# A change to a kernel

A Trainium2 kernel in raw Bass. Each change is traced through the code before it is run; then its result is given, and at the end why.

## The inputs

From the reference program:

~~~python
kernel_name = 'mk_decoder_postln_d1_seqx_r4_6f8ad3'
~~~

The reference program's inputs, by name, type and shape:

~~~text
x: float32 [1, 2048, 256]
ctx_1024: float32 [1, 1601, 256]
mask_Bx1x1xS2_bf1: bool [1, 1, 1, 1601]
L0_attn_qkv_w: float32 [768, 256]
L0_attn_proj_w: float32 [256, 256]
L0_attn_proj_b: float32 [256]
L0_attn_slopes: float32 [16]
L0_xattn_Wq: float32 [256, 256]
L0_xattn_Wk: float32 [256, 256]
L0_xattn_Wv: float32 [256, 256]
L0_xattn_Wo: float32 [256, 256]
L0_ffn_router_w: float32 [8, 256]
L0_ffn_w1: float32 [8, 1024, 256]
L0_ffn_b1: float32 [8, 1024]
L0_ffn_w2: float32 [8, 256, 1024]
L0_ffn_b2: float32 [8, 256]
~~~

## The kernel

This version passes the check below. Parts that the changes do not touch are left out, as marked.

~~~python
from contextlib import ExitStack
import concourse.bass as bass
from concourse import mybir
import numpy as np
ALU = mybir.AluOpType
ACT = mybir.ActivationFunctionType
AX = mybir.AxisListType
F32 = mybir.dt.float32
F32R = mybir.dt.float32r
BF16 = mybir.dt.bfloat16
U8 = mybir.dt.uint8
I32 = mybir.dt.int32
P = 128
N = 2048
C = 256
CT = C // P
H = 16
D = C // H
NX = 1601
NXP = -(-NX // P) * P
TT = N // P
QB = 512
NQB = N // QB
E = 8
F = 1024
FT = F // P
SB = 128
HB2 = SB // P
NTILES = 2 * N // SB + E - 1
NSLOT = NTILES * SB
NBLK = NSLOT // P
STEPS = N // SB
PER = FT * C
HEADS_OF_F = 4
HB_TILE = FT // HEADS_OF_F
WBUF = 3
ROWS = N + P
XSLOTS = 4
ROUND = 12582912.0
PARTS = 3
MASK_ROW = 12
S0 = 13
HL = 2
BIAS_ROWS = 4
PAIR_ROWS = 3 * D
M_ROWS = BIAS_ROWS + PAIR_ROWS
S_ROWS = M_ROWS + HL
HALF = N // 2
SUM_AT = 2
LEAD = 5
WIDE = 4 * (SUM_AT + 1)
RING = 3
PRING = 12
XRING = CT * N // QB
SBANKS = 3
RSLOTS = 2
TABLE = N - P + HALF
XCH = 402
MASKED = -1.0e38
SCALE = float(D) ** -0.5
MAX_BIAS = 8.0
EPS = 1e-5
GT4 = 4
BIASED_BESIDE = 5
NG = TT // GT4
class Plan:
    def __init__(self, nk, chunk, causal, single, vparts, sequences):
        self.nk = nk
        self.single = single
        self.beats = 1 if single else 2
# ... lines 71 to 74 left out
        self.causal = causal
        self.nu = NQB * nk
        self.nb = nk
        self.nm = (4 if single else 2) * TT
        self.prologue = self.fills(0, self.nm, 1) + [("shift", 0, 0, 1, None)] + self.fills(0, self.first(LEAD), 2)
    def first(self, slot):
        return self.nm * slot // self.nb
    def fills(self, first, end, ahead, swap=0):
        order = sorted(range(first, end), key=lambda n: n ^ swap)
        edge = {0: "first"} if first == 0 else {}
        if end == self.nm:
            edge[len(order) - 1] = "last"
        if self.single:
            return [("max", n // 8 + TT // 2 * (n // 2 % 2), n // 4 % 2 * 2 + n % 2, ahead, edge.get(i)) for i, n in enumerate(order)]
        return [("max", n // 4 + TT // 2 * (n % 2), n // 2 % 2, ahead, edge.get(i)) for i, n in enumerate(order)]
    def sequence(self, b):
        return self.sequences[self.first((b + LEAD) % self.nb + 1) - self.first((b + LEAD) % self.nb)].split()
    def order(self, b):
        if self.causal:
            last = b // 4
            return (last, 2, 3, 1 - last) if last < 2 else (last, 0, 1, 5 - last)
        if self.first((b + LEAD) % self.nb + 1) - self.first((b + LEAD) % self.nb) == 4:
            kinds = (1, 1, 0, 0)
        else:
            kinds = (1, 0, 0, 1)
        lead = self.first((b + LEAD) % self.nb) // 2 % 2
        free = [[0, 1], [2, 3]]
        return tuple(free[(kind + lead) % 2].pop(0) for kind in kinds)
    def ring_items(self, b, h):
        whole = isinstance(h, int)
        items = []
        slot = b + LEAD
        swap = 1 if self.causal and b < self.nb // 2 else 0
        if slot < self.nb:
            if not (whole and h + 1 >= H):
                items += self.fills(self.first(slot), self.first(slot + 1), 1, swap)
        elif not (whole and h + 2 >= H):
            slot -= self.nb
            items += self.fills(self.first(slot), self.first(slot + 1), 2, swap)
        if b == self.nb - LEAD and not (whole and h + 1 >= H):
            items.append(("shift", 0, 0, 1, None))
        if b == SUM_AT and not (whole and h == 0):
            items.append(("sum", 0, 0, -1, None))
        return items
    def head_items(self, h):
        return [i for b in range(self.nb) for i in self.ring_items(b, h)]
    def ring_before(self, h):
        if isinstance(h, int):
            return len(self.prologue) + sum(len(self.head_items(g)) for g in range(h))
        each = len(self.head_items(1))
        return h * each + (self.ring_before(1) - each)
    def static_before(self, h, c):
        return self.ring_before(h)
    def shift_end(self, h):
        if isinstance(h, int) and h == 0:
            return self.nm + 1
        before = h - 1
        items = self.head_items(before if isinstance(before, int) else 1)
        at = [i[0] for i in items].index("shift")
        return self.ring_before(before) + at + 1
    def max_end(self, h):
        if isinstance(h, int) and h == 0:
            return self.nm
        before = h - 1
        items = self.head_items(before if isinstance(before, int) else 1)
        at = [i[0] == "max" and i[3] == 1 for i in items]
        return self.ring_before(before) + len(at) - at[::-1].index(True)
SELF = Plan(TT, QB, True, False, 1, {2: "m S0 m S1 m S2 m V0 m S3"})
CROSS = Plan(NXP // P, XCH, False, True, 1, {4: "S0 m m S1 S2 m V0 S3 m", 5: "S0 m S1 m m S2 m S3 m V0"})
def layer(nc, x, xT, ctxT, mask, wqkvT, wrotT, wpT, bp, slopes, xwqT, xwkT, xwvT, xwoT, rT, w1T, b1T, w2T, b2,
          cosT, sinT, constQ, constQX, constKL, constK0, ones3, ident, identb, dist, distT, sel, pick, out):
    with ExitStack() as ctx:
        def sb(name, shape, dt=F32):
            return ctx.enter_context(nc.sbuf_tensor(name, shape, dt))
        def ps(name, shape, dt=F32):
            return ctx.enter_context(nc.psum_tensor(name, shape, dt))
        def sem(name):
            return ctx.enter_context(nc.semaphore(name))
        X = sb("X", [P, TT, C])
        AT = sb("AT", [P, TT, C])
        XT = sb("XT", [P, CT, N])
# ... lines 156 to 167 left out
        persistent, sb = sb, lambda name, shape, dt=F32: attention_memory.enter_context(nc.sbuf_tensor(name, shape, dt))
        attention_memory = ExitStack()
        VAf = sb("VA", [P, TT * C])
        VA = VAf[:, :].rearrange("p (t c) -> p t c", c=C)
        CXf = sb("CX", [P, CT * NXP])
        CX = CXf[:, :].rearrange("p (k n) -> p k n", k=CT)
# ... lines 174 to 179 left out
        VX = sb("VX", [P, NXP // P, C])
        oper = sb("oper", [P, RING * (HALF + N)], F32R)
        QO = oper[:, 0:RING * HALF].rearrange("p (r n) -> p r n", r=RING)
        KO = oper[:, RING * HALF:].rearrange("p (r n) -> p r n", r=RING)
        VS = sb("VS", [P, RING, TT, 2 * D])
# ... lines 185 to 190 left out
        PT = [flatXT[:, i * QB:(i + 1) * QB] for i in range(XRING)] + [late[:, i, :] for i in range(PRING - XRING)]
        QF = late[:, 0:3, :]
        ATT = late[:, :, :].rearrange("p (b k) n -> p b k n", b=2)
        scratch = late[:, 3, :]
        DB = sb("DB", [P, RING, P])
# ... lines 196 to 203 left out
        OS = sb("OS", [P, QB])
# ... lines 205 to 216 left out
        CM = sb("CM", [P, TT, 4])
        NM = sb("NM", [P, TT])
        zeros = sb("zeros", [P, P])
        SHW = sb("SHW", [P, P])
        MT = sb("MT", [HL * TT, P], F32R)
        RC = sb("RC", [P, 4, 4, 1])
# ... lines 223 to 227 left out
        HID = sb("HID", [P, 2, FT, SB])
        XS = sb("XS", [P, XSLOTS, HB2, C])
        XST = sb("XST", [P, 2, CT, SB])
        YB = sb("YB", [P, HB2, C])
        YS = sb("YS", [P, 2, HB2, C])
# ... lines 233 to 237 left out
        S2 = sb("S2", [P, 2, TT, E])
        rest = sb("rest", [P, TT, E])
        peak = sb("peak", [P, 2, TT])
        first = sb("first", [P, 2, TT])
# ... lines 242 to 275 left out
        OL = flatXT[:, 0:TT * P].bitcast(BF16).rearrange("p (n s) -> p n s", s=P)
        OH = flatXT[:, TT * P:TT * P + TT * NBLK].bitcast(BF16).rearrange("p (n b) -> p n b", b=NBLK)
        OV = flatAT[:, 0:2 * TT * NBLK].bitcast(BF16).rearrange("p (n v b) -> p n v b", v=2, b=NBLK)
        OG = flatAT[:, 2 * TT * NBLK:5 * TT * NBLK].bitcast(BF16).rearrange("p (n v b) -> p n v b", v=3, b=NBLK)
# ... lines 280 to 290 left out
        B = [banks[:, i * QB:(i + 1) * QB] for i in range(8)]
        S = B[0:SBANKS]
        R = [banks[:, (SBANKS + 2 * i) * QB:(SBANKS + 2 * i + 2) * QB] for i in range(RSLOTS)]
        R1 = B[SBANKS:SBANKS + 2 * RSLOTS]
        OA = B[7]
        O = B[6:8]
        qD = nc.dram_tensor("qD", [HL, C, N], F32).ap()
        kD = nc.dram_tensor("kD", [HL, C, N], F32).ap()
        qxD = nc.dram_tensor("qxD", [HL, C, N], F32).ap()
        kxD = nc.dram_tensor("kxD", [HL, C, NXP], F32).ap()
        slD = nc.dram_tensor("slD", [6 * H, N], F32).ap()
        negD = nc.dram_tensor("negD", [1, N], F32).ap()
        xnD = nc.dram_tensor("xnD", [ROWS, C], F32).ap()
        sumD = nc.dram_tensor("sumD", [ROWS, C], F32).ap()
# ... lines 305 to 404 left out
        SA, XA = Att("self"), Att("cross")
        block = ctx.enter_context(nc.Block())
        def items_of(kind, n):
            return [(kind, half, c * n, n) for half in range(CT) for c in range(4)]
        ROPE = items_of("q", QB)[0:4] + items_of("k", QB)[0:4] + items_of("q", QB)[4:] + items_of("k", QB)[4:]
        NOW, BESIDE = 8, 16
# ... lines 411 to 413 left out
        NPREP = len(PREP1)
        NVX = NXP // P
        beside_rope = 2 * (BESIDE - NOW)
        beside_keys = beside_rope + NPREP - BESIDE
        AHEAD = 6
        EARLY = NPREP + 4
        def bank_of(i):
            if i < NPREP:
                return B[2 * (i % 2)]
            return B[6 + i % 2] if i < EARLY else B[i % 2]
        def values_beside(n):
            return [n // 4] if n % 4 == 0 and n // 4 < NVX else []
        def score_bank(plan, u, h, c):
            if h < H - 1 or u < WIDE:
                return S[(c * plan.nu + u) % SBANKS]
            n = (u - WIDE) % (SBANKS + 2 * RSLOTS)
            return R1[n] if n < 2 * RSLOTS else S[(c * plan.nu + WIDE + n - 2 * RSLOTS) % SBANKS]
        def head_steps(engine, body):
            for h in range(H):
                body(h, h % RING, h // RING)
        @block.sync
        def _(sp):
# ... lines 436 to 445 left out
            sp.dma_start(rS[:, :, :], rT.rearrange("(k p) n -> p k n", p=P)).then_inc(s_m, 16)
            def store_parts(items, first):
                for n, (kind, half, c0, w) in enumerate(items):
                    i = first + n
                    sp.wait_ge(s_lo, i + 1)
                    sp.dma_start(dest[kind][:, half * P:(half + 1) * P, c0:c0 + w].rearrange("s r c -> r s c"),
                                 parts[:, i % 3, :, 0:w].bitcast(F32)).then_inc(s_st[i % 3], 16)
            def stored(count):
                for i in range(3):
                    sp.wait_ge(s_st[i], 16 * ((count - i + 2) // 3))
# ... lines 456 to 460 left out
            def attention_loads(A, plan, qsrc, ksrc):
                alibi = A is SA
                QF32, KF32 = QO.bitcast(F32), KO.bitcast(F32)
                def load_queries(h, c):
                    head = bass.ds(h * D, D)
                    ld = A.loaded[c]
                    for g in range(2):
                        q = QF32[64 * g + BIAS_ROWS:64 * g + M_ROWS, c, :]
                        cols = slice(g * HALF, (g + 1) * HALF)
                        sp.dma_start(q[0:2 * D, :], qsrc[0:2, head, cols]).then_inc(ld, 16)
                        sp.dma_start(q[2 * D:3 * D, :], qsrc[0, head, cols]).then_inc(ld, 16)
                def load_keys(h, c):
                    head = bass.ds(h * D, D)
                    ld = A.loaded[c]
                    for g in range(2):
                        k = KF32[64 * g + BIAS_ROWS:64 * g + M_ROWS, c, 0:plan.nk * P]
                        sp.dma_start(k[0:2 * D, :], ksrc[0:1, head, :].to_broadcast([2, D, plan.nk * P])).then_inc(ld, 16)
                        sp.dma_start(k[2 * D:3 * D, :], ksrc[1, head, :]).then_inc(ld, 16)
                        if alibi:
                            sp.dma_start(KF32[64 * g + 1:64 * g + BIAS_ROWS:2, c, :],
                                         slD[bass.ds(h * 6, 6), :][0:4:2, :]).then_inc(ld, 16)
                def place_shift(h, c):
                    if alibi:
                        sp.wait_ge(A.freed, plan.max_end(h))
                        for g in range(2):
                            cols = slice(g * HALF, (g + 1) * HALF)
                            q = QF32[64 * g:64 * g + BIAS_ROWS, c, :]
                            sp.dma_start(q[0:BIAS_ROWS:2, :], slD[bass.ds(h * 6, 6), cols][0:4:2, :]).then_inc(A.shift_loaded, 16)
                            sp.dma_start(q[1:BIAS_ROWS:2, :], negD[:, cols].to_broadcast([2, HALF])).then_inc(A.shift_loaded, 16)
                    sp.wait_ge(A.freed, plan.shift_end(h))
                    for g in range(2):
                        for s in range(HL):
# ... lines 493 to 495 left out
                def place_positions(r):
                    sp.wait_ge(s_clear, r + 1)
                    for g in range(2):
                        sp.dma_start(KF32[64 * g:64 * g + BIAS_ROWS:2, r, :],
                                     posS).then_inc(s_const, 16)
# ... lines 501 to 530 left out
                def step(h, c, turn):
                    whole = isinstance(h, int)
                    if not (whole and (h == 0 or h + 2 >= H)):
                        sp.wait_ge(A.scores, plan.nu * h)
                        load_queries(h + 2, (c + 2) % RING)
                        load_keys(h + 2, (c + 2) % RING)
                    if not (whole and h + 1 >= H):
                        place_shift(h + 1, (c + 1) % RING)
                    if not alibi and whole and h in resident_at:
                        for e in resident_at[h]:
                            load_expert(e)
                head_steps(sp, step)
            def load_expert(e):
                sp.dma_start(W2R[:, e * PER:(e + 1) * PER].rearrange("p (f c) -> p f c", f=FT),
                             w2T[e * F:(e + 1) * F, :].rearrange("(f p) c -> p f c", p=P)).then_inc(s_we, 16)
# ... lines 546 to 548 left out
            sp.dma_start(xwv[:, :, :], xwvT.rearrange("(k p) n -> p k n", p=P)).then_inc(s_c, 16)
            sp.wait_ge(SA.scores, SELF.nu * H)
            sp.wait_ge(s_mask, 2)
            for r in range(RING):
# ... lines 553 to 564 left out
            def expert_of(i):
                return sp.value_load(own[0:1, i:i + 1], min_val=0, max_val=E - 1)
            def load_weights(i, e):
                if i >= WBUF:
                    sp.wait_ge(s_hid, (i - WBUF + 1) * HB_TILE)
                sp.dma_start(W1[:, i % WBUF, :, :],
                             w1T[bass.ds(e * C, C), :].rearrange("(k p) f -> p k f", p=P)).then_inc(s_w1[i % WBUF], 16)
            def load_biases(i, e):
                b = i % 2
                if i >= 2:
                    sp.wait_ge(s_gelu, (i - 1) * HB_TILE)
                sp.dma_start(b1E[:, b, :], b1T[:, bass.ds(e * FT, FT)]).then_inc(s_b1[b], 16)
                if i >= 2:
                    sp.wait_ge(s_yrd, (i - 1) * HB2)
                sp.dma_start(b2E[:, b, :], b2[bass.ds(e, 1), :].to_broadcast([P, C])).then_inc(s_b2[b], 16)
# ... lines 580 to 595 left out
        def _(pool):
# ... lines 597 to 617 left out
            def clear(r):
                pool.tensor_scalar(QO[:, r, :], base[:, 0:HALF], 0.0, None, ALU.mult)
                pool.tensor_scalar(KO[:, r, :], base[:, 0:N], 0.0, 1.0, ALU.mult, ALU.add).then_inc(s_clear, 1)
# ... lines 621 to 635 left out
            def attention(A, plan, V):
# ... lines 637 to 639 left out
                def stage(h, c):
                    if alibi:
                        pool.tensor_tensor(DB[:, c, :], dTS[:, :], sl8[:, bass.ds(h, 1)].to_broadcast([P, P]), ALU.mult)
                    pool.tensor_copy(VS[:, c, 0:nk, 0:D], V[:, 0:nk, bass.ds(h * D, D)]).then_inc(A.v, 1)
                def table(h, c, piece):
                    lo, hi = cuts[piece], cuts[piece + 1]
                    dst = table0 if isinstance(h, int) and h == 0 else tables[c]
                    pool.tensor_tensor(dst[:, lo:hi], base[:, lo:hi], sl8[:, bass.ds(h, 1)].to_broadcast([P, hi - lo]),
                                       ALU.mult).then_inc(A.table, 1)
                def step(h, c, turn):
# ... lines 650 to 657 left out
                    for kt in range(nk):
# ... lines 659 to 671 left out
                        if ahead and kt == 1:
# ... lines 673 to 675 left out
                            pool.wait_ge(A.v, h + 3)
                            pool.wait_ge(A.freed, plan.ring_before(h))
                        elif ahead and 2 <= kt <= 9:
                            pool.sem_inc(s_cue, 1)
# ... lines 680 to 705 left out
            attention(SA, SELF, VA)
            pool.wait_ge(SA.scores, SELF.nu * H)
            for r in range(RING):
                for g in range(2):
# ... lines 710 to 712 left out
            pool.memset(CX[:, :, NX:NXP], 0.0).then_inc(s_zero, 1)
            pool.wait_ge(SA.pv, SELF.nb * H)
            group_scales(0)
            attention(XA, CROSS, VX)
# ... lines 717 to 719 left out
            pool.iota(desc[:, :], pattern=[[-1, E]], base=E, channel_multiplier=0,
                      allow_small_or_imprecise_dtypes=True).then_inc(s_aux, 1)
            pool.wait_ge(s_aux, 2)
            pool.affine_select(lowerF[:, :], ones[:, :], pattern=[[1, P]], compare_op=ALU.is_gt, fill=0.0,
# ... lines 724 to 727 left out
            pool.iota(steps[:, :], pattern=[[SB, STEPS]], base=0, channel_multiplier=0,
                      allow_small_or_imprecise_dtypes=True).then_inc(s_aux, 1)
            pool.iota(count[:, :], pattern=[[1, NTILES]], base=0, channel_multiplier=0,
                      allow_small_or_imprecise_dtypes=True).then_inc(s_aux, 1)
            pool.affine_select(under[:, :, :], ones[:, 0:E * E].rearrange("p (e f) -> p e f", f=E), pattern=[[1, E], [-1, E]],
                               compare_op=ALU.is_gt, fill=0.0, base=0, channel_multiplier=0).then_inc(s_aux, 1)
            pool.iota(seatLo[:, :], pattern=[[1, P]], base=1, channel_multiplier=0,
                      allow_small_or_imprecise_dtypes=True).then_inc(s_aux, 1)
            pool.iota(seatHi[:, :], pattern=[[1, NBLK]], base=0, channel_multiplier=0,
                      allow_small_or_imprecise_dtypes=True).then_inc(s_aux, 1)
            pool.iota(turns[:, :], pattern=[[1, TT]], base=0, channel_multiplier=0,
                      allow_small_or_imprecise_dtypes=True).then_inc(s_aux, 1)
            pool.iota(lane[:, :], pattern=[[1, 1]], base=1, channel_multiplier=1,
                      allow_small_or_imprecise_dtypes=True).then_inc(s_aux, 1)
            pool.iota(spare[:, :], pattern=[[1, 1]], base=N + 1, channel_multiplier=1,
                      allow_small_or_imprecise_dtypes=True).then_inc(s_aux, 1)
            group_scales(1)
            pool.wait_ge(s_same, 1)
# ... lines 746 to 755 left out
            def gather(i):
                for j in range(HB2):
                    blk = i * HB2 + j
                    pool.indirect_dma_start(XS[:, i % XSLOTS, j, :], None, xnD[:, :],
                                            bass.IndirectOffsetOnAxis(ap=owner[:, blk:blk + 1], axis=0)).then_inc(s_xs[i % XSLOTS], 16)
# ... lines 761 to 764 left out
            for i in range(NTILES):
# ... lines 766 to 768 left out
                for j in range(HB2):
# ... lines 770 to 773 left out
                    pool.indirect_dma_start(sumD[:, :], bass.IndirectOffsetOnAxis(ap=owner[:, blk:blk + 1], axis=0),
                                            YS[:, i % 2, j, :], None, compute_op=ALU.add).then_inc(s_add, 16)
            for g in range(TT // 4):
                c = slice(4 * g, 4 * g + 4)
                pool.wait_ge(s_varF, 4 * (g + 1))
                pool.tensor_scalar(varF[:, 0, c], aggF[:, c, 1], EPS, None, ALU.add).then_inc(s_sdF, 1)
                pool.tensor_scalar(varF[:, 1, c], aggF[:, c, 0], -1.0, None, ALU.mult).then_inc(s_sdF, 1)
                pool.wait_ge(s_sdF, 3 * g + 2)
                pool.tensor_tensor(varF[:, 4, c], varF[:, 0, c], inverse_root[:, :].to_broadcast([P, 4]), ALU.pow).then_inc(s_sdF, 1)
# ... lines 783 to 786 left out
        def _(pe):
            def prep(i, part, pair):
# ... lines 789 to 802 left out
                if part == 1 or not rope:
                    mm.then_inc(s_prep, 1)
            def v_proj(src, wt, off, t, i, bank):
                for k in range(CT):
                    mm = pe.matmul(bank[:, 0:C], src[:, k, t * P:(t + 1) * P], wt[:, k, off:off + C],
                                   start=(k == 0), stop=(k == CT - 1))
                mm.then_inc(s_v, 1)
# ... lines 810 to 818 left out
            def beside_maxima(n):
                if n < beside_rope:
                    i = NOW + n // 2
                    prep(i, n % 2, ((B[0], B[1]), (B[2], B[7]))[i % 2])
                elif n < beside_keys:
                    if n == beside_rope:
                        pe.wait_ge(s_prepfree, BESIDE)
                        pe.wait_ge(s_c, 16 * 5)
                        pe.wait_ge(s_zero, 3)
                    i = BESIDE + n - beside_rope
                    prep(i, 0, (B[2 * (i % 2)],))
            def attention(A, plan):
                alibi = A is SA
                nk, ch = plan.nk, plan.chunk
                def ring_item(item, pos, bank, h, c):
                    kind, a, b, ahead, edge = item
                    slot = (R1 if plan.single else R)[bank % plan.slots]
                    if pos >= plan.slots:
                        pe.wait_ge(A.freed, pos + (1 - plan.slots))
                    if kind == "max":
                        c2 = (c + ahead) % RING
                        if edge == "first":
                            pe.wait_ge(A.loaded[c2], loads_due(h, c, ahead))
                        g = a // (TT // 2)
                        col = a % (TT // 2) * P
                        for n in range(plan.beats):
                            k0 = (plan.beats * b + n) * ch
                            mm = pe.matmul(slot[:, n * QB:n * QB + ch], QO[64 * g:64 * g + M_ROWS, c2, col:col + P],
                                           KO[64 * g:64 * g + M_ROWS, c2, k0:k0 + ch], start=True, stop=True)
                            if n + 1 < plan.beats:
                                yield
                        mm.then_inc(A.filled, 1)
                    elif kind == "shift":
                        pe.wait_ge(A.cols, h + 2)
                        pe.transpose(slot[:, 0:P], SHW[:, :], idf[:, :]).then_inc(A.filled, 1)
                    else:
                        pe.wait_ge(A.saved, h + (1 + ahead))
                        for t in range(4):
                            mm = pe.transpose(slot[:, t * P:(t + 1) * P], OS[:, t * P:(t + 1) * P], idf[:, :])
                        mm.then_inc(A.filled, 1)
                    yield
                turn_now = [0]
                def loads_due(h, c, ahead):
                    per = 16 * (10 if alibi else 8)
                    if isinstance(h, int):
                        return per * ((h + ahead) // RING + 1)
                    return (turn_now[0] + ((c + ahead) // RING + 1)) * per
                def scores_bank(u, h, c):
                    if h == H - 1 and WIDE <= u < WIDE + 2 * RSLOTS:
                        pe.wait_ge(A.freed, plan.ring_before(H))
                    elif h == H - 1 and u >= WIDE:
                        pe.wait_ge(A.exps, plan.nu * h + (u + 1 - SBANKS - 2 * RSLOTS))
                    elif not (h == 0 and u < SBANKS):
                        pe.wait_ge(A.exps, plan.nu * h + (u + 1 - SBANKS))
                    return score_bank(plan, u, h, c)
                def scores_unit(b, n, h, c):
                    u = 4 * b + n
                    qb = plan.order(b)[n]
                    bank = scores_bank(u, h, c)
                    if alibi and n == 0:
                        pe.wait_ge(A.zeroed, TT * h + (b + 1))
                    g, q0 = qb // 2, qb % 2 * QB
                    pe.matmul(bank, KO[64 * g:64 * g + S_ROWS, c, b * P:(b + 1) * P], QO[64 * g:64 * g + S_ROWS, c, q0:q0 + QB],
                              start=True, stop=True).then_inc(A.scores, 1)
                def pv_batch(b, h, c, part=0):
                    if part == 0:
# ... lines 885 to 945 left out
            def project_norm(call, A, plan, w):
                pe.wait_ge(A.freed, plan.ring_before(H) + 1)
                b0 = call * NG * CT
                def turn_heads(g):
                    if g:
                        pe.wait_ge(s_att, b0 + CT * g)
                    for k in range(CT):
                        for q in range(GT4):
                            mm = pe.transpose(B[k][:, q * P:(q + 1) * P], AT[:, GT4 * g + q, k * P:(k + 1) * P], idf[:, :])
                        mm.then_inc(s_tr, 1)
                def project(g):
                    pe.wait_ge(s_att, b0 + CT * (g + 1))
                    if g:
                        pe.wait_ge(s_pjr, (call * NG + g) * 2)
                    for q in range(GT4):
                        for k in range(CT):
                            mm = pe.matmul(B[2 + q // 2][:, q % 2 * C:(q % 2 + 1) * C], ATT[:, g % 2, k, q * P:(q + 1) * P],
                                           w[:, k, :], start=(k == 0), stop=(k == CT - 1), skip_group_check=True)
                        if q % 2:
                            mm.then_inc(s_pj, 1)
                def turn_stream(g):
                    pe.wait_ge(s_xn, call * TT + GT4 * (g + 1))
                    if g:
                        pe.wait_ge(s_xts, b0 + CT * g)
                    for k in range(CT):
                        for q in range(GT4):
                            mm = pe.transpose(B[4 + k][:, q * P:(q + 1) * P], X[:, GT4 * g + q, k * P:(k + 1) * P], idf[:, :])
                        mm.then_inc(s_xt, 1)
                def router(g):
                    pe.wait_ge(s_xts, b0 + CT * (g + 1))
                    for t in range(GT4 * g, GT4 * (g + 1)):
                        for k in range(CT):
                            mm = pe.matmul(B[7][:, t * E:(t + 1) * E], XT[:, k, t * P:(t + 1) * P], rS[:, k, :],
                                           start=(k == 0), stop=(k == CT - 1), skip_group_check=True)
                    if g + 1 == NG:
                        mm.then_inc(s_log, 1)
                def read_stream(g):
                    if call:
                        router(g)
                    else:
                        pe.wait_ge(s_xts, b0 + CT * (g + 1))
                        prep(NPREP + g, 0, (bank_of(NPREP + g),))
# ... lines 988 to 1009 left out
            pe.wait_ge(s_zero, 4)
            pe.wait_ge(s_lo, NPREP + len(PREP2))
            pe.wait_ge(s_mrow, 16 * 2 * RING)
            pe.wait_ge(s_qone, 2 * RING)
# ... lines 1014 to 1017 left out
            pe.matmul(B[6][:, 0:P], held[:, :, :].rearrange("p t e -> p (t e)"), onesB[:, :], start=True, stop=True,
                      skip_group_check=True).then_inc(s_sum, 1)
            pe.matmul(B[5][:, 0:TT * E], lower[:, :], held[:, :, :].rearrange("p t e -> p (t e)"), start=True, stop=False,
                      skip_group_check=True)
# ... lines 1022 to 1024 left out
            pe.matmul(B[4][:, 0:E], fill[:, :], later[:, TT, :], start=True, stop=True,
                      skip_group_check=True).then_inc(s_order, 1)
            for n in range(2 * TT):
                if n % TT == 0:
# ... lines 1029 to 1040 left out
            HB, OB, XB = B[0:4], B[4:6], B[6:8]
            def expert_at(i):
                return pe.value_load(ownAt[0:1, i:i + 1], min_val=0, max_val=(E - 1) * PER)
            def transpose_tile(i):
                pe.wait_ge(s_xs[i % XSLOTS], 16 * HB2 * (i // XSLOTS + 1))
                if i >= 2:
                    pe.wait_ge(s_xss, i - 1)
                for k in range(CT):
                    mm = pe.transpose(XB[i % 2][:, k * SB:(k + 1) * SB], XS[:, i % XSLOTS, 0, k * P:(k + 1) * P], idf[:, :])
                mm.then_inc(s_xst, 1)
# ... lines 1051 to 1063 left out
            def second_layer(i, at):
                b = i % 2
                pe.wait_ge(s_gelu, (i + 1) * HB_TILE)
                if i >= 2:
                    pe.wait_ge(s_yrd, i - 1)
                for f in range(FT):
                    mm = pe.matmul(OB[b][:, 0:C], HID[:, b, f, :], W2R[:, bass.ds(at + f * C, C)],
                                   start=(f == 0), stop=(f == FT - 1))
                mm.then_inc(s_moe, 1)
# ... lines 1073 to 1085 left out
        def _(act):
            def prep(first, end):
                for i in range(first, end):
                    kind, half, c0, w = (PREP1 + PREP2)[i]
                    if kind in "qk":
                        act.wait_ge(s_q, i + 1)
                    else:
                        act.wait_ge(s_prep, i + 1)
                    if i >= 3:
                        act.wait_ge(s_st[i % 3], 16 * (i // 3))
                    src = QF[:, i % 3, 0:w] if kind in "qk" else bank_of(i)[:, 0:w]
                    act.activation(parts[:, i % 3, 0, 0:w], src, ACT.Copy, scale=SCALE if kind == "xq" else 1.0).then_inc(s_hi, 1)
            def v_save(V, n, first, pair):
                for t in range(n):
                    act.wait_ge(s_v, first + t + 1)
                    act.activation(V[:, t, :], pair[t % 2][:, 0:C], ACT.Copy).then_inc(s_vs, 1)
            HB = B[0:4]
# ... lines 1103 to 1106 left out
            def attention(A, plan):
                def save(h):
                    act.wait_ge(A.pv, plan.nb * (h + 1))
                    if not (isinstance(h, int) and h == 0):
                        act.wait_ge(A.freed, plan.ring_before(h + 1))
                    act.activation(OS[:, :], OA, ACT.Copy).then_inc(A.saved, 1)
                def step(h, c, turn):
                    first = isinstance(h, int) and h == 0
                    for u in range(plan.nu):
                        if A is SA and u % 4 == 0:
                            act.wait_ge(A.biased, TT * h + (u // 4 + 1))
                        else:
                            act.wait_ge(A.scores, plan.nu * h + (u + 1))
                        if u % 4 == 0 and not (first and u < PRING):
                            act.wait_ge(A.pv, plan.nb * h + (u // 4 - PRING // 4 + 1))
                        act.activation(PT[(c * plan.nu + u) % PRING], score_bank(plan, u, h, c), ACT.Exp).then_inc(A.exps, 1)
                        if u == 3 and not first:
                            save(h - 1)
                head_steps(act, step)
                save(H - 1)
            def root(i):
                act.wait_ge(s_var, i + 1)
                act.activation(var[:, i % 2, 1:2], var[:, i % 2, 0:1], ACT.Sqrt).then_inc(s_sd, 1)
            def transposes(call):
                b0 = call * NG * CT
                def save_heads(g):
                    for k in range(CT):
                        act.wait_ge(s_tr, b0 + CT * g + k + 1)
                        if g >= 2 and k == 0:
                            act.wait_ge(s_pj, (call * NG + g - 1) * 2)
                        act.activation(ATT[:, g % 2, k, :], B[k][:, :], ACT.Copy).then_inc(s_att, 1)
                def save_stream(g):
                    for k in range(CT):
                        act.wait_ge(s_xt, b0 + CT * g + k + 1)
                        act.activation(XT[:, k, GT4 * g * P:GT4 * (g + 1) * P], B[4 + k][:, :], ACT.Copy).then_inc(s_xts, 1)
# ... lines 1142 to 1164 left out
            def save_rows(i):
                act.wait_ge(s_xst, i + 1)
                if i >= 2:
                    act.wait_ge(s_hid, (i - 1) * HB_TILE)
                act.activation(XST[:, i % 2, :, :].rearrange("p k n -> p (k n)"), B[6 + i % 2][:, 0:CT * SB], ACT.Copy).then_inc(s_xss, 1)
            def normalize(g):
                act.wait_ge(s_nF, g + 1)
                for t in range(4 * g, 4 * g + 4):
                    act.activation(X[:, t, :], AT[:, t, :], ACT.Identity, bias=varF[:, 5, t:t + 1],
                                   scale=varF[:, 4, t:t + 1]).then_inc(s_outn, 1)
# ... lines 1175 to 1194 left out
        def _(dve):
            links = {}
            def link(ins, s):
                links[s] = links.get(s, 0) + 1
                ins.then_inc(s, 1)
                dve.wait_ge(s, links[s])
            def rope(i, pair):
                kind, half, c0, w = PREP1[i]
                dve.wait_ge(s_prep, i + 1)
                if i >= 3:
                    dve.wait_ge(s_lo, i - 2)
                if i >= 2:
                    dve.wait_ge(s_q, i - 1)
                dve.tensor_tensor(T1[:, i % 2, 0:w], pair[0][:, 0:w], cosS[:, c0:c0 + w], ALU.mult)
                dve.tensor_tensor(T2[:, i % 2, 0:w], pair[1][:, 0:w], sinS[:, c0:c0 + w], ALU.mult).then_inc(s_prepfree, 1)
                dve.wait_ge(s_prepfree, i + 1)
                dve.tensor_tensor(QF[:, i % 3, 0:w], T1[:, i % 2, 0:w], T2[:, i % 2, 0:w], ALU.add).then_inc(s_q, 1)
            def low(i):
                kind, half, c0, w = (PREP1 + PREP2)[i]
                dve.wait_ge(s_hi, i + 1)
                high = parts[:, i % 3, 0, 0:w].bitcast(F32)
                if kind in "qk":
                    dve.tensor_tensor(parts[:, i % 3, 1, 0:w], QF[:, i % 3, 0:w], high, ALU.subtract).then_inc(s_lo, 1)
                else:
                    dve.scalar_tensor_tensor(out=parts[:, i % 3, 1, 0:w], in0=bank_of(i)[:, 0:w],
                                             scalar=SCALE if kind == "xq" else 1.0, in1=high,
                                             op0=ALU.mult, op1=ALU.subtract).then_inc(s_lo, 1)
            dve.memset(slopeF, 1.0).then_inc(s_chain, 1)
            dve.memset(SHW[:, :], 0.0).then_inc(s_chain, 1)
            links[s_chain] = 2
            dve.wait_ge(s_chain, 2)
# ... lines 1226 to 1231 left out
            link(dve.tensor_reduce(slRow[:, 6:7], slRow[:, 3:6], AX.X, ALU.add), s_chain)
            dve.tensor_scalar(slopeF, slopeF, slRow[:, 6:7], None, ALU.mult).then_inc(s_sl, 1)
            dve.tensor_scalar(sl8[:, :], slB[:, :], MAX_BIAS, None, ALU.mult).then_inc(s_sl, 1)
            dve.wait_ge(s_rope, 32)
            for i in range(NOW):
# ... lines 1237 to 1242 left out
            def beside_maxima(n):
                if n < beside_rope:
                    i = NOW + n // 2
                    if n % 2:
                        rope(i, ((B[0], B[1]), (B[2], B[7]))[i % 2])
                    elif n:
                        low(i - 1)
                elif n <= beside_keys:
                    low(BESIDE + n - beside_rope - 1)
            def attention(A, plan):
                alibi = A is SA
                ch = plan.chunk
                def ring_item(item, pos, bank, h, c):
                    kind, a, b, ahead, edge = item
                    slot = (R1 if plan.single else R)[bank % plan.slots]
                    x0 = b * HALF - a * P
                    biased = kind == "max" and alibi and x0 < P - 1
                    if alibi and edge == "first":
                        dve.wait_ge(A.table, 8 * h + 8 * (1 + ahead))
                    dve.wait_ge(A.filled, pos + 1)
                    if biased:
                        dve.sem_inc(s_seen, 1)
                    if kind == "max":
                        if plan.single:
                            dve.tensor_reduce(CM[:, a, b:b + 1], slot[:, 0:ch], AX.X, ALU.max).then_inc(A.freed, 1)
                        elif not alibi:
                            dve.tensor_reduce(CM[:, a, b:b + 1], slot.rearrange("p (n k) -> p n k", n=2)[:, :, 0:ch],
                                              AX.XY, ALU.max).then_inc(A.freed, 1)
                        elif not biased:
                            dve.tensor_reduce(CM[:, a, b:b + 1], slot, AX.X, ALU.max).then_inc(A.freed, 1)
                        else:
                            src = table0 if isinstance(h, int) and h + ahead == 0 else tables[(c + ahead) % RING]
                            at = x0 + N - P
                            dve.tensor_tensor_reduce((skip0 if h + ahead == 0 else skip)[bank % 2], slot, src[:, at:at + HALF], 1.0, -3.0e38,
                                                     ALU.add, ALU.max, CM[:, a, b:b + 1]).then_inc(A.freed, 1)
                        if edge == "last":
                            n = (h + ahead) * 2
                            dve.wait_ge(A.freed, pos + 1)
                            dve.tensor_reduce(NM[:, :], CM[:, :, 0:2 * (3 - plan.beats)], AX.X, ALU.max, negate=True).then_inc(A.chain, 1)
                            dve.wait_ge(A.chain, n + 1)
                            dve.tensor_copy(SHW[:, 0:TT].bitcast(F32R), NM[:, :]).then_inc(A.chain, 1)
                            dve.wait_ge(A.chain, n + 2)
                            dve.tensor_tensor(SHW[:, TT:2 * TT].bitcast(F32R), NM[:, :], SHW[:, 0:TT], ALU.subtract).then_inc(A.cols, 1)
                    elif kind == "shift":
                        if not (isinstance(h, int) and h < 0):
                            dve.wait_ge(A.shift_loaded, (h + 1) * (16 * (8 if alibi else 4)))
                        dve.tensor_copy(MT[:, :], slot[0:HL * TT, 0:P]).then_inc(A.freed, 1)
                    else:
                        v = slot[:, 0:QB].rearrange("p (r q j) -> p r q j", r=4, q=4)
                        dve.reciprocal(RC[:, :, :, :], v[:, :, :, D:D + 1]).then_inc(A.sums, 1)
                        dve.wait_ge(A.sums, h + (1 + ahead))
                        dve.tensor_tensor(AT[:, :, bass.ds((h + ahead) * D, D)].rearrange("p (q r) d -> p r q d", r=4),
                                          v[:, :, :, 0:D], RC[:, :, :, :].to_broadcast([P, 4, 4, D]), ALU.mult).then_inc(A.freed, 1)
                def step(h, c, turn):
                    pos, bank, off = plan.ring_before(h), plan.static_before(h, c), 0
                    for b in range(plan.nb):
                        if alibi:
                            tile = score_bank(plan, 4 * b, h, c)[:, b % 4 * P:(b % 4 + 1) * P]
                            dve.wait_ge(A.scores, plan.nu * h + (4 * b + 1))
                            dve.tensor_tensor(tile, tile, DB[:, c, :], ALU.add).then_inc(A.biased, 1)
                        for item in plan.ring_items(b, h):
                            ring_item(item, pos + off, bank + off, h, c)
                            off += 1
                pos = 0
                if alibi:
                    for n in range(AHEAD):
                        beside_maxima(n)
                for item in plan.prologue:
                    ring_item(item, pos, pos, -1, RING - 1)
                    if alibi:
                        beside_maxima(pos + AHEAD)
                    pos += 1
                head_steps(dve, step)
                end = plan.ring_before(H)
                ring_item(("sum", 0, 0, 0, None), end, end, H - 1, 0)
            def group_norms(call):
                for g in range(NG):
                    p = g % 2
                    for h in range(2):
                        t0 = GT4 * g + 2 * h
                        y = X[:, t0:t0 + 2, :].rearrange("p t c -> p (t c)")
                        dve.wait_ge(s_pj, (call * NG + g) * 2 + h + 1)
# ... lines 1325 to 1341 left out
            def glink(ins):
                gc[0] += 1
                ins.then_inc(s_gc, 1)
                dve.wait_ge(s_gc, gc[0])
            wide = [P, TT, E]
            logits = B[7][:, 0:TT * E].rearrange("p (t e) -> p t e", e=E)
            def best_of(values, c):
                glink(dve.tensor_reduce(peak[:, c, :], values, AX.X, ALU.max))
                glink(dve.tensor_tensor(eqs[:, c, :, :], values, peak[:, c, :].unsqueeze(2).to_broadcast(wide), ALU.is_equal))
                glink(dve.tensor_tensor(ranked[:, c, :, :], eqs[:, c, :, :], desc[:, :].unsqueeze(1).to_broadcast(wide), ALU.mult))
                glink(dve.tensor_reduce(first[:, c, :], ranked[:, c, :, :], AX.X, ALU.max))
                glink(dve.tensor_tensor(S2[:, c, :, :], ranked[:, c, :, :], first[:, c, :].unsqueeze(2).to_broadcast(wide), ALU.is_equal))
            dve.tensor_reduce(same[:, :], idf[:, :].rearrange("p (t e) -> p e t", e=E), AX.X, ALU.add).then_inc(s_same, 1)
            dve.wait_ge(s_log, 1)
            dve.wait_ge(s_aux, 2)
            best_of(logits, 0)
            glink(dve.scalar_tensor_tensor(out=rest[:, :, :], in0=S2[:, 0, :, :], scalar=-3.0e38, in1=logits, op0=ALU.mult, op1=ALU.add))
            best_of(rest[:, :, :], 1)
            dve.tensor_tensor(held[:, :, :], S2[:, 0, :, :], S2[:, 1, :, :], ALU.add).then_inc(s_cnt, 1)
            dve.tensor_tensor(odds[:, 0, :], peak[:, 1, :], peak[:, 0, :], ALU.subtract).then_inc(s_odds, 1)
            dve.wait_ge(s_sum, 1)
            dve.tensor_copy(fill[:, :], B[6][:, 0:P]).then_inc(s_tot, 1)
# ... lines 1364 to 1383 left out
            glink(dve.tensor_reduce(ownF[:, :], past[:, :, :], AX.X, ALU.add))
            dve.tensor_scalar(own[:, :], ownF[:, :], float(E - 1), None, ALU.min).then_inc(s_own, 1)
            dve.tensor_scalar(ownAt[:, :], ownF[:, :], float(E - 1), float(PER), ALU.min, ALU.mult).then_inc(s_own, 1)
            hiN = hi[:, :, :].rearrange("p k t -> p (k t)").unsqueeze(2).to_broadcast([P, 2 * TT, NBLK])
# ... lines 1388 to 1419 left out
            for i in range(NTILES):
# ... lines 1421 to 1428 left out
                dve.wait_ge(s_yrd, i + 1)
                dve.tensor_scalar(YS[:, b, 0, :], YB[:, 0, :], gateS[:, i:i + 1], None, ALU.mult).then_inc(s_ysv, 1)
            def spread(g):
                dve.wait_ge(s_fin[g], 16)
                for t in range(4 * g, 4 * g + 4):
                    link(dve.bn_stats(statsF[:, t, :], AT[:, t, :]), s_ln)
                for t in range(4 * g, 4 * g + 4):
                    dve.bn_aggr(aggF[:, t, :], statsF[:, t, :]).then_inc(s_varF, 1)
            for g in range(TT // 4):
                spread(g)
def _tables():
    def bf(v):
        return (np.ascontiguousarray(v, dtype=np.float32).view(np.uint32) >> 16).astype(np.uint16)
    pos = np.arange(N)
# ... lines 1443 to 1446 left out
    cosT = np.tile(np.concatenate([cos, cos]), (P // D, 1)).astype(np.float32) * root
    sinT = np.tile(np.concatenate([-sin, sin]), (P // D, 1)).astype(np.float32) * root
# ... lines 1449 to 1469 left out
def kernel(**inputs):
# ... lines 1471 to 1488 left out
    for name, v in a.items():
        v = np.ascontiguousarray(v)
        arrays[f"in_{name}_dram"] = v
        aps[name] = nc.dram_tensor(f"in_{name}_dram", v.shape, mybir.dt.from_np(v.dtype), kind="ExternalInput").ap()
        if v.dtype == np.uint16:
            aps[name] = aps[name].bitcast(BF16)
    aps["out"] = nc.dram_tensor("out_0_dram", (1, N, C), F32, kind="ExternalOutput").ap().rearrange("o n c -> (o n) c")
# ... lines 1496 to 1499 left out
~~~

## The check

Each version is built for the chip and then run in the instruction-level simulator with its race detector on. The run must end, and the outputs must be finite and agree with the reference within bounds. A version can fail by a data race, a semaphore race, a deadlock, NaN or inf, wrong values, a read of memory that it has not written, or a refusal by the build. The simulator fills memory that was never written with NaN and refuses most reads of bytes that still belong to an earlier tile.

## Change 1, to the kernel above

~~~diff
--- before.py
+++ after.py
@@ -88,6 +88,8 @@
             return [("max", n // 8 + TT // 2 * (n // 2 % 2), n // 4 % 2 * 2 + n % 2, ahead, edge.get(i)) for i, n in enumerate(order)]
         return [("max", n // 4 + TT // 2 * (n % 2), n // 2 % 2, ahead, edge.get(i)) for i, n in enumerate(order)]
     def sequence(self, b):
+        if self.causal and b == SUM_AT:
+            return "S0 m S1 m m S2 m V0 S3 m".split()
         return self.sequences[self.first((b + LEAD) % self.nb + 1) - self.first((b + LEAD) % self.nb)].split()
     def order(self, b):
         if self.causal:
@@ -114,7 +116,7 @@
         if b == self.nb - LEAD and not (whole and h + 1 >= H):
             items.append(("shift", 0, 0, 1, None))
         if b == SUM_AT and not (whole and h == 0):
-            items.append(("sum", 0, 0, -1, None))
+            items.insert(0 if self.causal else len(items), ("sum", 0, 0, -1, None))
         return items
     def head_items(self, h):
         return [i for b in range(self.nb) for i in self.ring_items(b, h)]
@@ -139,7 +141,7 @@
         items = self.head_items(before if isinstance(before, int) else 1)
         at = [i[0] == "max" and i[3] == 1 for i in items]
         return self.ring_before(before) + len(at) - at[::-1].index(True)
-SELF = Plan(TT, QB, True, False, 1, {2: "m S0 m S1 m S2 m V0 m S3"})
+SELF = Plan(TT, QB, True, False, 1, {2: "m S0 m S1 m S2 m V0 S3"})
 CROSS = Plan(NXP // P, XCH, False, True, 1, {4: "S0 m m S1 S2 m V0 S3 m", 5: "S0 m S1 m m S2 m S3 m V0"})
 def layer(nc, x, xT, ctxT, mask, wqkvT, wrotT, wpT, bp, slopes, xwqT, xwkT, xwvT, xwoT, rT, w1T, b1T, w2T, b2,
           cosT, sinT, constQ, constQX, constKL, constK0, ones3, ident, identb, dist, distT, sel, pick, out):
@@ -1120,7 +1122,7 @@
                         if u % 4 == 0 and not (first and u < PRING):
                             act.wait_ge(A.pv, plan.nb * h + (u // 4 - PRING // 4 + 1))
                         act.activation(PT[(c * plan.nu + u) % PRING], score_bank(plan, u, h, c), ACT.Exp).then_inc(A.exps, 1)
-                        if u == 3 and not first:
+                        if u == (2 if A is SA else 3) and not first:
                             save(h - 1)
                 head_steps(act, step)
                 save(H - 1)
@@ -1252,6 +1254,14 @@
             def attention(A, plan):
                 alibi = A is SA
                 ch = plan.chunk
+                def head_maxima(h, pos):
+                    n = 2 * h
+                    dve.wait_ge(A.freed, pos + 1)
+                    dve.tensor_reduce(NM[:, :], CM[:, :, 0:2 * (3 - plan.beats)], AX.X, ALU.max, negate=True).then_inc(A.chain, 1)
+                    dve.wait_ge(A.chain, n + 1)
+                    dve.tensor_copy(SHW[:, 0:TT].bitcast(F32R), NM[:, :]).then_inc(A.chain, 1)
+                    dve.wait_ge(A.chain, n + 2)
+                    dve.tensor_tensor(SHW[:, TT:2 * TT].bitcast(F32R), NM[:, :], SHW[:, 0:TT], ALU.subtract).then_inc(A.cols, 1)
                 def ring_item(item, pos, bank, h, c):
                     kind, a, b, ahead, edge = item
                     slot = (R1 if plan.single else R)[bank % plan.slots]
@@ -1275,14 +1285,6 @@
                             at = x0 + N - P
                             dve.tensor_tensor_reduce((skip0 if h + ahead == 0 else skip)[bank % 2], slot, src[:, at:at + HALF], 1.0, -3.0e38,
                                                      ALU.add, ALU.max, CM[:, a, b:b + 1]).then_inc(A.freed, 1)
-                        if edge == "last":
-                            n = (h + ahead) * 2
-                            dve.wait_ge(A.freed, pos + 1)
-                            dve.tensor_reduce(NM[:, :], CM[:, :, 0:2 * (3 - plan.beats)], AX.X, ALU.max, negate=True).then_inc(A.chain, 1)
-                            dve.wait_ge(A.chain, n + 1)
-                            dve.tensor_copy(SHW[:, 0:TT].bitcast(F32R), NM[:, :]).then_inc(A.chain, 1)
-                            dve.wait_ge(A.chain, n + 2)
-                            dve.tensor_tensor(SHW[:, TT:2 * TT].bitcast(F32R), NM[:, :], SHW[:, 0:TT], ALU.subtract).then_inc(A.cols, 1)
                     elif kind == "shift":
                         if not (isinstance(h, int) and h < 0):
                             dve.wait_ge(A.shift_loaded, (h + 1) * (16 * (8 if alibi else 4)))
@@ -1300,6 +1302,8 @@
                             tile = score_bank(plan, 4 * b, h, c)[:, b % 4 * P:(b % 4 + 1) * P]
                             dve.wait_ge(A.scores, plan.nu * h + (4 * b + 1))
                             dve.tensor_tensor(tile, tile, DB[:, c, :], ALU.add).then_inc(A.biased, 1)
+                        if b == plan.nb - LEAD and h + 1 < H:
+                            head_maxima(h + 1, pos + off - 1)
                         for item in plan.ring_items(b, h):
                             ring_item(item, pos + off, bank + off, h, c)
                             off += 1
@@ -1309,6 +1313,8 @@
                         beside_maxima(n)
                 for item in plan.prologue:
                     ring_item(item, pos, pos, -1, RING - 1)
+                    if item[4] == "last":
+                        head_maxima(0, pos)
                     if alibi:
                         beside_maxima(pos + AHEAD)
                     pos += 1
~~~

### Trace

1. Diff in order.
   - `sequence`: SELF block 2 gets its own tokens.
   - `ring_items`: for the causal plan the "sum" item moves to the front of block 2.
   - SELF string: one `m` fewer, and `V0 S3` adjacent.
   - ACT `step`: the SELF `save(h - 1)` (OA = B[7] to OS) runs after u=2, not u=3.
   - DVE: the `edge == "last"` block becomes `head_maxima`, touching CM, NM, SHW, `A.freed`, `A.chain` and `A.cols`. It is called in block `nb - LEAD` after the bias add, and in the prologue.

2. Counts. SELF has nb=16, nm=32, so `first(s)=2s`. Each block has two max items of two beats, which is four yields. Block 2 adds sum (h>0), five yields. Block 11 adds shift, five yields. The new block 2 string holds five `m` and the ordinary string holds four. Does block 11, with five yields and four `m`, lose its shift? The token loop is in the left-out lines (885 to 945).
   CROSS gives evidence. It has nb=13, nm=64, one beat. Block 8 has `first(1)-first(0)=4` max items plus shift, five yields, against four `m`. Block 2 has `first(8)-first(7)=39-34=5` max plus sum, six yields, against five `m`. That is unchanged and passes through the same PE `attention`, so yields beyond the tokens are issued there. Block 11's shift follows S3. The reverse case (h=0 block 2: four yields, five `m`) matches the old ordinary SELF block, which also had a spare `m`.

3. Item positions. Do PE and DVE agree on slot and position? DVE walks `plan.ring_items`, and `ring_before`, `max_end` and `shift_end` count the same lists. Sum moves only inside block 2. The last ahead-1 max is in block 10 and shift is in block 11, so `max_end` and `shift_end` keep their values. `edge` is attached inside `fills`, before the insertion, so it stays on the same max. SELF slots are `R[bank % 2]`. Sum now takes the slot at q and the two max items q+1 and q+2; each filler waits `A.freed >= pos - 1`, so the item two earlier has been read.

4. Sum placed early, h=1. PE in block 2 issues S0 (u=8), then sum, which waits `A.saved >= h`. DVE in block 2 waits `A.scores >= 16*4*h + 9`, adds the bias, then waits for sum's fill. S0 precedes sum on PE, so that wait is met. ACT reaches `save(h-1)` after u=2, whose score is already issued. For h=15 block 2 has only sum. u=12 then waits `A.freed >= ring_before(16)`, and sum belongs to block 2, before WIDE=12. R1 reuse is therefore still behind sum's DVE read.

5. Save after u=2. It waits `A.pv >= 16*h` and `A.freed >= ring_before(h)`. PE score u waits exps `u-2`: u=5 needs 3, and u=6 needs 4, so u=6 now depends on the save, where before only u=7 (needing 5) did. If the last pv batch of head h-1 were issued in block 1 by `V0`, between S2 and S3, the old order would work and the new one would hang.
   Which block holds that pv? `pv_batch` is mostly left out, but CROSS decides. CROSS block 1 has `first(7)-first(6)=34-29=5` fills, string `S0 m S1 m m S2 m S3 m V0`: V0 comes after S3 (u=7). CROSS still saves after u=3, so its u=7 needs exps 5, behind the save and all pv of h-1. Were that pv in block 1's V0, the base would hang. It must be issued in an earlier block, provided both plans use the same lag in this shared function. In SELF it then precedes all of block 1, including u=6. No cycle appears.

6. The freed half of that wait. DVE frees the items of head h-1, block 15, before adding the bias of head h, block 0, and ACT's exp u=0 waits for that bias. The count is already reached at u=2.

7. OA and OS. Could pv of head h write OA before the save reads it? Under the old order exps 4 did not imply the save, so pv had to wait on something at least as late as `saved` or exps 5; both still cover the earlier save. OS is overwritten by the save only after `A.freed >= ring_before(h)`, which includes the previous sum's DVE read and hence its PE transposes. The PE sum reading OS waits on `A.saved`.

8. `head_maxima` in SELF. At b=11 the argument is `pos + off - 1`, so the wait is `A.freed >= pos + off`, exactly all items through block 10, the old value. CROSS: nb-LEAD=8, the last fill is in block 7 (end `first(13)=64`), again just before. CM is next written by block 8 or 11's ahead-2 max, after the reduce has completed through `A.chain >= n+1`. The VectorE page says program order alone does not make a same-engine read-after-write safe; the freed and chain waits supply the completion between CM, NM and SHW.

9. Chain values. Prologue item 31 carries "last" and calls `head_maxima(0, 31)`: wait freed 32, chain 1 and 2, cols 1. Head h calls with h+1: chain 2h+3 and 2h+4, cols h+2. Old n was `(h + ahead) * 2` with ahead 1, identical. Head 15 has no ahead-1 fills and the guard `h + 1 < H` skips it. The prologue's second fills end at 10, not 32, so there is no second "last".

10. Delay in block 11. DVE now waits for score u=44 and adds the bias before publishing cols. Can PE be stuck at shift before S0? Items are max q, max q+1, shift q+2; S0 is the second token, issued after one beat of max q. Max q waits freed q-1 and q+1 waits freed q, all from block 10. Shift waits freed q+1 and cols h+2, both met by DVE once S0 is out. In CROSS there is no bias wait at all. SHW is rewritten long after the previous shift, whose fill DVE waited for before its MT copy.

11. Neighbours. `s_seen` increments stay one per biased max, in the same relative order; in block 2 they follow sum. No printed line waits on them, and most Pool steps are left out. The sync `place_shift` waits on `max_end` and `shift_end` with unchanged values. Operands are the same as before; no buffer is added.

12. Weighing. No printed line gives a fault. The riskiest alteration is the save after u=2, with its new dependency of u=6, through exps 4, on the save. It is closed by CROSS's `S3 m V0` order, which places the last pv in an earlier block. Next is the missing `m` in block 11, closed by CROSS's surplus yields. The remaining doubt is in the unseen PE token loop and the Pool waits. The forecast is a pass.

Verdict before the run: it passes the check (chance of passing: 84 in 100).

### Result

The version deadlocked.

~~~text
DeadlockException: Deadlock detected!
simulate(): machine quiescent with 11 timeline(s) still parked — deadlock:
  Core 0: DVE waits for PE, PE waits for DVE.
  Core 0: DVE is stuck at I-25634 (TensorTensor, kernel.py:1304): self_scores_ready (Sem199) is 940 and must be >= 941. PE I-9099 (Matmult, kernel.py:883) would add 1, but comes 2 instructions after I-9096, where PE is stuck; 83 more instructions would add to it.
  Core 0: PE is stuck at I-9096 (Matmult, kernel.py:855): self_shift_cols_ready (Sem211) is 15 and must be >= 16. DVE I-25640 (TensorTensor, kernel.py:1264) would add 1, but comes 3 instructions after I-25634, where DVE is stuck.
  Core 0: PL is stuck at I-3320 (EventSemaphore, just before kernel.py:668): self_scores_ready (Sem199) is 940 and must be >= 944. PE I-9099 (Matmult, kernel.py:883) would add 1, but comes 2 instructions after I-9096, where PE is stuck; 83 more instructions would add to it.
  Core 0: SP is stuck at I-464 (DMACopy, kernel.py:496): self_ring_
~~~

## Trying a fix

`self_scores_ready` 940 is 64 * 14 + 44: head 14 stands before block 11's S0. DVE, in the bias add, needs 941. PE needs `self_shift_cols_ready` 16, `h + 2`, which only `head_maxima(15, ...)` behind that add supplies. Head 14 has no maxima two heads ahead, so block 11's ring holds only "shift". The SELF string's leading `m` issues it before S0. Earlier heads issue a beat of a maximum there. Moving `head_maxima` behind the bias closed the cycle; SP's line is cut. A repair must put S0 before the shift. Moving the maxima back would also do, but loses the bias-first order, so block 11 takes block 2's string: S0 first, five `m` for its five yields. CROSS starts both strings with S0 and adds no bias.

~~~diff
--- before.py
+++ after.py
@@ -89,5 +89,5 @@
         return [("max", n // 4 + TT // 2 * (n % 2), n // 2 % 2, ahead, edge.get(i)) for i, n in enumerate(order)]
     def sequence(self, b):
-        if self.causal and b == SUM_AT:
+        if self.causal and b in (SUM_AT, self.nb - LEAD):
             return "S0 m S1 m m S2 m V0 S3 m".split()
         return self.sequences[self.first((b + LEAD) % self.nb + 1) - self.first((b + LEAD) % self.nb)].split()
~~~

In head 14, S0 of block 11 now precedes the shift, so the bias add and `head_maxima` can finish and raise the columns count to 16. Earlier heads place two maxima in four `m` slots and the shift in the fifth, after S3; ring positions and counts stay. The new risk is a left-out Pool or PE wait tied to a maximum before S0. Block 2 already ran this string in fourteen heads, so a pass is likely. Chance of passing: 88 in 100.

The patched version passed the check.

The pass confirms that the order S0, then shift ends the cycle: a cure, whose price is that no beat of a maximum stands ahead of S0 in block 11 any more. It was not run on a chip. "A repair must put S0 before the shift" is too strong: calling `head_maxima` ahead of the bias add would serve. "fourteen heads" should be fifteen, 0 to 14. That each `m` takes one yield rests on the left-out token loop.

## Why change 1 failed

Two engines that each wait for what the other issues later never proceed. Before the change, DVE published the columns with block 10's last maximum, so the shift's wait needed nothing of block 11. By the code the two waits are unsatisfiable, and the Trainium skill's page on debugging hangs names that as a cause of kernel hangs, so a chip would be expected to hang too (not run).

The trace in hindsight. Step 10 asked the right question, whether PE can be stuck at the shift before S0. It closed it with "Items are max q, max q+1, shift q+2; S0 is the second token, issued after one beat of max q", a list taken to hold for every head. Step 2's "Block 11 adds shift, five yields" holds only up to head 13: head 14 has one yield, and head 15 has none. Its "Block 11's shift follows S3" fails for head 14 as well, where the shift takes the leading `m` and comes before S0.

Step 9 tried head 15 and its guard but not head 14, the last head that still publishes cols. Step 12 closed the risk of a surplus yield in block 11 and missed the head with too few.

Step 10's remark that CROSS has no bias wait is right. The patched version keeps the save after u=2, so the conclusion of steps 5 to 7 that it causes no hang agrees with that run.

To carry over. When a signal is moved behind another wait in a software-pipelined loop, rerun the item list for each of the last heads, where prefetch items drop out, and check what the other engine meets first in that block.
